# A change to a kernel

A Trainium2 kernel in raw Bass. Each change is traced through the code before it is run; then its result is given, and at the end why.

## The inputs

From the reference program:

~~~python
kernel_name = 'mk_seq_postln_d1_jaxref_r4_a7640d'
_drawn_inputs = setup_inputs
def setup_inputs(seed: int=0):
    np.random.seed(seed)
    _w = jnp.asarray
    def _L0_attn_setup():
        import jax, jax.numpy as jnp
        import numpy as np
        B, S, D, H = (2, 512, 512, 16)
        HD = D // H
        key = jax.random.key(seed)
        kx, kq, kk, kv, ko = jax.random.split(key, 5)
        scale = 1.0 / np.sqrt(D)
        return {'x': jax.random.normal(kx, (B, S, D), dtype=jnp.float32), 'wq': jax.random.normal(kq, (D, D), dtype=jnp.float32) * scale, 'wk': jax.random.normal(kk, (D, D), dtype=jnp.float32) * scale, 'wv': jax.random.normal(kv, (D, D), dtype=jnp.float32) * scale, 'wo': jax.random.normal(ko, (D, D), dtype=jnp.float32) * scale}
    _L0_attn_in = _L0_attn_setup()
    def _L0_ffn_setup():
        import jax, jax.numpy as jnp
        import numpy as np
        RANK = 64
        SCALING = 1.0 / RANK
        TEMPERATURE = 1.0
        key = jax.random.key(seed)
        k_x, k_a, k_b, k_w = jax.random.split(key, 4)
        B_, S, D = (4, 512, 512)
        E, R, O = (8, RANK, 512)
        x = jax.random.normal(k_x, (B_, S, D), dtype=jnp.float32)
        A = jax.random.normal(k_a, (E, R, D), dtype=jnp.float32) * (1.0 / np.sqrt(D))
        Bw = jax.random.normal(k_b, (E, O, R), dtype=jnp.float32) * 0.02
        Wr = jax.random.normal(k_w, (E, D), dtype=jnp.float32) * (1.0 / np.sqrt(D))
        br = jnp.zeros((E,), dtype=jnp.float32)
        return {'x': x, 'A': A, 'B': Bw, 'Wr': Wr, 'br': br}
    _L0_ffn_in = _L0_ffn_setup()
    _d = {'L0_attn_x': _L0_attn_in['x'], 'L0_attn_wq': _L0_attn_in['wq'], 'L0_attn_wk': _L0_attn_in['wk'], 'L0_attn_wv': _L0_attn_in['wv'], 'L0_attn_wo': _L0_attn_in['wo'], 'L0_ffn_A': _L0_ffn_in['A'], 'L0_ffn_B': _L0_ffn_in['B'], 'L0_ffn_Wr': _L0_ffn_in['Wr'], 'L0_ffn_br': _L0_ffn_in['br']}
    _x0 = _d['L0_attn_x']
    _d['L0_attn_x'] = jax.random.normal(jax.random.fold_in(jax.random.key(seed), 1), (4, 1024, 512), dtype=_x0.dtype)
    del _x0
    return _d
def setup_inputs(seed=0):
    import zlib
    import numpy as np
    out = dict(_drawn_inputs(seed))
    spreads = {'L0_ffn_br': (0.0, 0.8)}
    factors = {'L0_ffn_A': 8.0, 'L0_ffn_B': 8.0, 'L0_ffn_Wr': 8.0}
    for name, (base, spread) in spreads.items():
        noise = np.random.default_rng([zlib.crc32(name.encode()), seed]).standard_normal(out[name].shape)
        drawn = base * np.exp(spread * noise) if base else spread * noise
        out[name] = jnp.asarray(drawn.astype(out[name].dtype))
    for name, factor in factors.items():
        out[name] = (out[name] * factor).astype(out[name].dtype)
    return out
~~~

## The kernel

This version passes the check below. Parts that the changes do not touch are left out, as marked.

~~~python
from contextlib import ExitStack
import concourse.bass as bass
from concourse import mybir
def build_attention_lora_moe_block(nc, xT, x, wqT, wkT, wvT, woT, aT, bT, wrT, br, out):
    f32, f32r = mybir.dt.float32, mybir.dt.float32r
    ALU, ACT, AX = mybir.AluOpType, mybir.ActivationFunctionType, mybir.AxisListType
    D, TOK = xT.shape
    B, S, _ = x.shape
    E = br.shape[1]
    R = aT.shape[1] // E
    HD = 32
    H = D // HD
    KT = D // 128
    KB = S // 128
    PAIRS = H // 2
    QUADS = H // 4
    UNITS = 2 * KB
    HALVES = 2 * UNITS
    SLOTS = B * PAIRS
    LAST = SLOTS - 1
    MAXES = 4 * KB
    KS = 3 * HD + 2
    NP, NMX = 6, 3
    LEAD = 4
    MAX_AT = 26
    EPS, SCALING = 1e-5, 1.0 / R
    K_HI, K_LO, Q_HI, Q_LO = range(4)
    QK_OF = ((0, 0), (0, 1), (1, 0), (1, 1))
    FIRST_QK = ((0, 0), (1, 0), (0, 1), (1, 1))
    SLICES = 2 * QUADS
    PASSES = 3
    def piece_of(n):
        b, m = divmod(n, 16)
        if b > 1:
            return b, m % 8 // 2, m % 2, 1 - m // 8
        return (b, m // 4) + (FIRST_QK[m] if n < 4 else QK_OF[m % 4])
    def load_of(n):
        return SLICES + (n - 16) // 2 if n < 32 else n - 16
    def last_of(load):
        return 2 * load + 1 if load < 2 * SLICES else load + 16
    LOADS = load_of(16 * B - 1) + 1
    SHORT = ("t1", "t2", "lg", "xi")
    CHUNKS = {"qk": PASSES * KT, "v": PASSES * KT, "o": KT, "part": KT - 1, "h": PASSES * KT, "z": PASSES * KT, "t1": 1, "t2": 1,
              "lg": 1, "den": 1}
    COST = {"qk": 13, "v": 13, "h": 13, "z": 13, "t1": 24, "t2": 24}
    def cost(kind):
        return COST.get(kind, 48)
    def qks(b, first, n):
        return [("qk", 16 * b + first + m) for m in range(n)]
    def tiles(kind, b, first, n):
        return [(kind, KB * b + first + m) for m in range(n)]
    def expert_pieces(b, fill):
        fill = list(fill)
        some = [(1, 1), (2, 0), (1, 1), (1, 0), (1, 0), (0, 0), (1, 0), (1, 1), (1, 1), (1, 0)] if fill else [(0, 0)] * (KB + 2)
        def take(n, part):
            return [fill.pop(0) for _ in range(some[n][part])]
        at = KB * b
        pieces = take(0, 0) + [("t1", at)] + take(0, 1) + [("lg", at)] + take(1, 0) + [("h", at), ("t1", at + 1)]
        for t in range(KB):
            pieces += ([("z", at + t - 1)] if t else []) + [("t2", at + t)]
            pieces += ([("lg", at + t + 1)] if t + 1 < KB else []) + take(t + 2, 0)
            pieces += ([("h", at + t + 1)] if t + 1 < KB else []) + take(t + 2, 1) + ([("t1", at + t + 2)] if t + 2 < KB else [])
        return pieces + fill + [("z", at + KB - 1)]
    def spread(pieces, rooms):
        size = [cost(kind) * CHUNKS[kind] for kind, _ in pieces]
        total, spent, out, n = sum(size), 0, [], 0
        for room in range(len(rooms)):
            out.append([])
            until = total * sum(rooms[:room + 1]) / sum(rooms)
            while n < len(pieces) and (room + 1 == len(rooms) or spent + size[n] / 2 <= until):
                out[-1].append(pieces[n])
                spent += size[n]
                n += 1
        return out
    PLAN, FROM, TO = {}, {}, {}
    for batch in range(B):
        at, final = PAIRS * batch, batch + 1 == B
        if batch == 0:
            for n in range(3):
                PLAN[at + n] = qks(0, 4 + 4 * n, 4)
            TO[at] = 24
            PLAN[at + 3], FROM[at + 3] = qks(1, 0, 1), 18
            for n in range(3):
                PLAN[at + 4 + n] = qks(1, 1 + 4 * n, 4)
            PLAN[at + 7] = qks(1, 13, 3) + tiles("v", 1, 0, 1)
        else:
            whole = 1 if batch == 1 else 4
            outputs = tiles("o", batch - 1, 0, KB)
            first = 0 if batch == 1 else 2
            PLAN[at] = tiles("v", batch, whole, KB - whole) + outputs[:first]
            PLAN[at + 1] = outputs[first:6 + first]
            fill = qks(batch + 1, 0, 14) if not final else []
            for n, pieces in enumerate(spread(outputs[6 + first:] + expert_pieces(batch - 1, fill), [1] * 5)):
                PLAN[at + 2 + n] = pieces
            if not final:
                TO[at + 7], FROM[at + PAIRS] = 27, 8
            PLAN[at + 7] = tiles("part", 0, 0, 6) if final else qks(batch + 1, 14, 2) + tiles("v", batch + 1, 0, 4)
    OPENING = qks(0, 0, 4) + tiles("v", 0, 0, 6) + [("max_t", 0)] + tiles("v", 0, 6, 2)
    EARLY = {("v", n, PASSES * kt + PASSES - 1): 1 + (n > 2) for n in range(1, 6) for kt in range(KT)}
    FIRST_MAXES = [2 * KB * i + 2 * qb for i in range(2) for qb in range(KB // 2)]
    FIRST_MAXES += [m for m in range(MAXES) if m not in FIRST_MAXES]
    AT, ENDS = {}, {}
    ORDER = [piece for piece in OPENING if piece[0] != "max_t"]
    for s in range(SLOTS):
        chunks = [(kind, n, c) for kind, n in PLAN[s] for c in range(CHUNKS[kind])]
        begin, end, spent, total = FROM.get(s, 0), TO.get(s, HALVES), 0, sum(cost(kind) for kind, _, _ in chunks)
        for kind, n, c in chunks:
            half = HALVES * s + begin + int((end - begin) * (spent + cost(kind) / 2) / total)
            AT.setdefault(half, []).append((kind, n, c))
            if c + 1 == CHUNKS[kind]:
                ENDS.setdefault(half, []).append((kind, n))
            spent += cost(kind)
        ORDER += [piece for piece in PLAN[s] if piece[0] not in SHORT]
    LOAD_X, X_HIGH, X_PASS, X_LOW, KEEP_X, AGAIN_X = {}, {}, {}, {}, {}, {}
    for batch in range(1, B):
        for turn in range(2):
            c = turn if batch == 1 else 1 - turn
            if batch == 1:
                load, first, step = HALVES * 3 + (1, 9)[c], HALVES * 3 + 10 + 7 * c, 1
            elif turn == 0:
                load, first, step = HALVES * (PAIRS * (batch - 1) + 1) + 3, HALVES * (PAIRS * (batch - 1) + 1) + 11, 4
            else:
                load = 1 + max(half for half, done in ENDS.items() if ("qk", 16 * batch + 7) in done)
                first, step = load + 6, 2
            LOAD_X[load] = batch, c
            for kt in range(KT):
                place = first + step * kt
                X_HIGH[place - (batch == 1)] = X_LOW[place + 1] = batch, turn, kt
                if batch == 1:
                    X_PASS[place] = batch, turn, kt
            if batch > 1 and turn == 0:
                KEEP_X[place + 14] = batch
        if batch > 1:
            AGAIN_X[HALVES * PAIRS * batch - 4] = batch
    SPLIT_AT, WR_AT = {"a": HALVES * 4, "b": HALVES * 5 + 28}, HALVES * 2 + 20
    ITEMS, made = {}, MAXES
    for half in range(HALVES * SLOTS):
        s, h = divmod(half, HALVES)
        if s < 2:
            late = 5 * s
            until = MAXES * (s + 1) + min(MAXES, max(0, MAXES * (h + 1 - late) // (MAX_AT - late)))
            if s and h >= MAX_AT:
                until += 2 * (h + 1 - MAX_AT)
        else:
            until = half + 1 + MAXES + 2 * LEAD
        ITEMS[half] = range(made, max(made, min(until, MAXES * SLOTS)))
        made = ITEMS[half].stop
    def second(s):
        return s % 2 == 1 and (s < PAIRS - 1 or s > PAIRS * (B - 1))
    def tail(s):
        return s < PAIRS or s == LAST
    def adds(s):
        return UNITS - 2 - 2 * tail(s)
    ADDS_BEFORE = [sum(adds(q) // (1 + (q == LAST)) for q in range(s)) for s in range(SLOTS + 1)]
    def den_at(s):
        return 6 if tail(s - 1) or s % PAIRS == 0 else 11 if second(s) != second(s - 1) or s % PAIRS == 2 else 3
    def blocks(s, k):
        return ((k - 5) // 2, (k - 3) // 2) if k % 4 == 1 and k >= 5 else ()
    TURNS, TURN, FREES, frees = [], {}, {}, 0
    def next_turn(what):
        TURN[what], FREES[what] = len(TURNS), frees + (what[0] not in SHORT)
        TURNS.append(what)
        return FREES[what]
    for g in range(MAXES):
        frees = next_turn(("max", g))
    frees = next_turn(("max_t", 0))
    for half in range(HALVES * SLOTS):
        s, h = divmod(half, HALVES)
        for g in ITEMS[half]:
            frees = next_turn(("max", g))
        if h == MAX_AT and s < LAST:
            frees = next_turn(("max_t", s + 1))
        if s and h == den_at(s):
            frees = next_turn(("den", s - 1))
        if half in X_PASS:
            batch, turn, kt = X_PASS[half]
            frees = next_turn(("xi", 2 * KT * batch + KT * turn + kt))
        for kind, n, _ in AT.get(half, ()):
            if kind in SHORT:
                frees = next_turn((kind, n))
    FIRST = KB * (B - 1)
    CLOSING = [("part", KB - 2), ("den", LAST), ("part", KB - 1)] + [("o", FIRST + t) for t in range(5)]
    CLOSING += [("t1", FIRST), ("o", FIRST + 5), ("lg", FIRST), ("o", FIRST + 6), ("h", FIRST), ("t1", FIRST + 1), ("o", FIRST + 7)]
    CLOSING += [("lg", FIRST + 1)]
    for t in range(KB):
        CLOSING.append(("t2", FIRST + t))
        if t + 1 < KB:
            CLOSING.append(("h", FIRST + t + 1))
        if t + 2 < KB:
            CLOSING.append(("t1", FIRST + t + 2))
        CLOSING.append(("z", FIRST + t))
        if t + 2 < KB:
            CLOSING.append(("lg", FIRST + t + 2))
    NORM, NORMS = {}, []
    for batch in range(B):
        for kind in ("o", "z"):
            for t in range(0, KB, 2):
                alone = (batch, kind, t) == (B - 1, "z", KB - 2)
                for group in ([(t, 1), (t + 1, 1)] if alone else [(t, 2)]):
                    NORMS.append(group)
                    for m in range(group[1]):
                        NORM[kind, KB * batch + group[0] + m] = len(NORMS) - 1
    def ends(half, kind):
        return [n for k, n in ENDS.get(half, ()) if k == kind]
    ctx = ExitStack()
    with ctx:
        def sb(name, shape, dt=f32):
            return ctx.enter_context(nc.sbuf_tensor(name, shape, dt))
        def twins(name, shape):
            with nc.sbuf_tensor(name + "_f", shape, f32) as plain:
                pass
            return plain, sb(name, shape, f32r)
        def ps(name):
            return ctx.enter_context(nc.psum_tensor(name, [128, 512], f32))
        def sem(name):
            return ctx.enter_context(nc.semaphore(name))
        qk_d = nc.dram_tensor("qk_parts", (B, 4, D, S), f32).ap()
        wqk_d = nc.dram_tensor("wqk_parts", (SLICES, 128, 2, KT * 128), f32).ap()
        wv_d, a_d, b_d = (nc.dram_tensor(n, (128, 2, KT, D), f32).ap() for n in ("wv_parts", "a_parts", "b_parts"))
        x_d = nc.dram_tensor("x_parts", (B - 2, 128, 2, KT, 512), f32).ap()
        den_d = nc.dram_tensor("den_parts", (SLOTS, 4, 512), f32).ap()
        wqk_f, wqk_s = twins("wqk_s", [128, 2, 2, KT, 128])
        (wide_f, wide), (wb_f, wb), wo_s = twins("wide", [128, 2, KT, D]), twins("wb", [128, 2, KT, D]), sb("wo_s", [128, KT, D])
        (wr_f, wr_s), br_s = twins("wr_s", [128, KT, 2, E]), sb("br_s", [128, E])
        xT_f, xT_s = twins("xT_s", [128, 2, KT, 512])
        split = sb("split", [128, 2, 512], f32r)
        stack0, stack1 = sb("stack0", [128, 3, 2, S], f32r), sb("stack1", [128, 2, 2, S], f32r)
        V, P, Psum = sb("V", [128, KB, D]), sb("P", [128, NP, S]), sb("Psum", [128, 2, S])
        attT, attT_s = twins("attT", [128, KT, S])
        pv_s, den_s, spread_s = sb("pv_s", [128, 2, 512]), sb("den_s", [128, 512]), sb("spread_s", [128, 16])
        r, r_s = twins("r", [128, KB, D])
        turned, hm = sb("turned", [128, 4, D], f32r), sb("hm", [128, E * R])
        yT, hmT = turned[:, 0:2, :], turned[:, 2:4, :]
        mxc, mm = sb("mxc", [128, 2, MAXES]), sb("mm", [128, 2, KB])
        mrow = sb("mrow", [2 * KB, 2, 128], f32r)
        ident, ones, rank = sb("ident", [128, 128]), sb("ones", [128, 32]), sb("rank", [128, E])
        mhalf, mone, eps_s, settle = sb("mhalf", [128, 2]), sb("mone", [128, 2]), sb("eps_s", [128, 2]), sb("settle", [128, 1])
        stats, mv = sb("stats", [128, KB, 6]), sb("mv", [128, KB, 2])
        ve, nmean, rstd, nmr = sb("ve", [128, 2]), sb("nmean", [128, 2]), sb("rstd", [128, KB]), sb("nmr", [128, KB])
        lmax, nlmax = sb("lmax", [128, 1]), sb("nlmax", [128, 1])
        logits, lpart, lexp, lsum, lrec = sb("logits", [128, E]), sb("lpart", [128, E]), sb("lexp", [128, E]), sb("lsum", [128, 2]), sb("lrec", [128, 4])
        eq, eqm = sb("eq", [128, E]), sb("eqm", [128, 1])
        sc, mx, w = [ps(f"sc{i}") for i in range(2)], [ps(f"mx{i}") for i in range(NMX)], [ps(f"w{i}") for i in range(2)]
        pv = ps("pv")
        const_ready, ident_zero = sem("const_ready"), sem("ident_zero")
        x_loaded, r_loaded = [sem(f"x_loaded{i}") for i in range(2)], sem("r_loaded")
        x_hi, xi_ready, x_lo = sem("x_hi"), sem("xi_ready"), sem("x_lo")
        raw_loaded, slice_hi, slice_lo, slices_stored = [sem(f"raw_loaded{i}") for i in range(3)], sem("slice_hi"), sem("slice_lo"), sem("slices_stored")
        wqk_loaded = [sem(f"wqk_loaded{i}") for i in range(2)]
        wv_raw, wv_hi, wv_lo, wv_stored, wv_loaded = (sem(n) for n in ("wv_raw", "wv_hi", "wv_lo", "wv_stored", "wv_loaded"))
        tail_loaded, wo_loaded, wr_hi, wr_lo = sem("tail_loaded"), sem("wo_loaded"), sem("wr_hi"), sem("wr_lo")
        ab_raw, ab_hi, ab_lo, ab_stored = sem("ab_raw"), sem("ab_hi"), sem("ab_lo"), sem("ab_stored")
        a_loaded, b_loaded = sem("a_loaded"), sem("b_loaded")
        x_kept, x_again = sem("x_kept"), sem("x_again")
        yT_hi, hmT_hi = sem("yT_hi"), sem("hmT_hi")
        qk_ready, hi_done, lo_done, qk_stored = sem("qk_ready"), sem("hi_done"), sem("lo_done"), [sem(f"qk_stored{i}") for i in range(2)]
        v_ready, v_done = sem("v_ready"), sem("v_done")
        loaded0, loaded1 = [sem(f"loaded0_{i}") for i in range(3)], [sem(f"loaded1_{i}") for i in range(2)]
        first_half = [sem(f"first_half{i}") for i in range(2)]
        m_loaded = sem("m_loaded")
        mx_ready, mx_done, comb_done = sem("mx_ready"), sem("mx_done"), sem("comb_done")
        mt_ready, mhi_done = sem("mt_ready"), sem("mhi_done")
        sc_ready, exp_done, pv_done, pv_copied = sem("sc_ready"), sem("exp_done"), sem("pv_done"), sem("pv_copied")
        add_done, last_added, den_done = sem("add_done"), sem("last_added"), sem("den_done")
        den_spread, rec_done, rec_stored, rden_loaded = sem("den_spread"), sem("rec_done"), sem("rec_stored"), sem("rden_loaded")
        norm_done = sem("norm_done")
        part_ready, part_added, o_ready, o_added = sem("part_ready"), sem("part_added"), sem("o_ready"), sem("o_added")
        stats_done, mv_done, dev_step, nmr_done = sem("stats_done"), sem("mv_done"), sem("dev_step"), sem("nmr_done")
        y_done, t1_ready, yT_done = sem("y_done"), sem("t1_ready"), sem("yT_done")
        lg_ready, bias_done, eq_done, h_ready = sem("lg_ready"), sem("bias_done"), sem("eq_done"), sem("h_ready")
        lmax_done, lexp_done, eqm_done, lrec_done, hm_done = (sem(n) for n in ("lmax_done", "lexp_done", "eqm_done", "lrec_done", "hm_done"))
        t2_ready, hmT_done, z_ready, z_added = sem("t2_ready"), sem("hmT_done"), sem("z_ready"), sem("z_added")
        out_done, out_stored = sem("out_done"), sem("out_stored")
        FREED_BY = {"qk": lo_done, "v": v_done, "o": o_added, "part": part_added, "h": hm_done, "z": z_added, "t1": yT_done,
                    "t2": hmT_done, "lg": eq_done, "xi": x_lo}
        BANK, BEFORE = {}, {}
        for n, piece in enumerate(ORDER):
            BANK[piece], BEFORE[piece] = w[n % 2], ORDER[n - 2] if n > 1 else None
        for turn, piece in enumerate(TURNS):
            BANK[piece] = mx[turn % NMX]
        ring = [w[len(ORDER) % 2], mx[0], mx[1], mx[2], sc[0], sc[1], w[1 - len(ORDER) % 2]]
        for n, piece in enumerate(CLOSING):
            late = CLOSING[n - 7] if n > 6 else ORDER[-2] if n == 0 else ORDER[-1] if n == 6 else None
            BANK["last", piece], BEFORE["last", piece] = ring[n % 7], late
        def stack(q, i):
            return (stack0[:, q % 3, :, :], stack1[:, q % 2, :, :])[i]
        def tokens(tensor, b, t, n):
            return tensor.rearrange("b s d -> (b s) d")[S * b + 128 * t:S * b + 128 * (t + n), :] \
                .rearrange("(t p) d -> p t d", p=128)
        x_tail = xT_f[:, :, :, :].rearrange("p a k d -> p (a k) d")
        att_parts = attT_s[:, :, :].rearrange("p k t -> p (k t)")
        def sums(s):
            if not second(s):
                return Psum[:, :, :]
            if s < PAIRS:
                return wo_s[:, :, :].rearrange("p (i a) d -> p i (a d)", i=2)
            return wqk_f[:, :, :, :, :].rearrange("p i a k n -> p i (a k n)")
        def raw_slice(j, place):
            g, kind = j // 2, j % 2
            return place[:, KT * kind:KT * kind + KT, 128 * g:128 * g + 128]
        def slice_parts(j):
            if j < 2:
                return [wqk_s[:, j, n, :, :] for n in range(2)]
            return [att_parts[:, 512 * j:512 * j + 512].rearrange("p (k n) -> p k n", n=128), raw_slice(j, r_s)]
        def parts(n):
            return yT if n < 16 and n % 2 else split
        def x_half(b, c):
            return (wb_f, wb) if b < 2 and c else (xT_f, xT_s)
        def res(b):
            return x_tail if b + 1 == B else r[:, :, :]
        def den_half(s):
            return HALVES * (s + 1) + den_at(s + 1)
        def norm_half(s):
            return HALVES * (s + 2) + 4 if s and s % PAIRS == 0 else den_half(s) + 13
        def summed(v):
            p, k = divmod(v, UNITS)
            if p == LAST:
                return (add_done, last_added)[k % 2], (ADDS_BEFORE[p] if k % 2 == 0 else 0) + max(k // 2, 1)
            return add_done, ADDS_BEFORE[p] + (k if k < 2 else k - 2) + 1
        CONSTS = 4 + 3 + E
        block = ctx.enter_context(nc.Block())
        @block.sync
        def _(sp):
            xT_v = xT.rearrange("(k p) t -> p k t", p=128)
            def load_raw(n, part):
                for kind, source in enumerate((wqT, wkT)):
                    sp.dma_start(r[:, KT * kind:KT * kind + KT, part], source.rearrange("(k p) n -> p k n", p=128)[:, :, part]) \
                        .then_inc(raw_loaded[n], 16)
            def store_slice(j):
                sp.wait_ge(slice_lo, j + 1)
                for n, half in enumerate(slice_parts(j)):
                    sp.dma_start(wqk_d[j, :, n, :].rearrange("p (k n) -> p k n", n=128), half.bitcast(f32)).then_inc(slices_stored, 16)
            def load_weights(j):
                sp.wait_ge(slices_stored, 32 * SLICES)
                sp.wait_ge(qk_ready, 4 if j < SLICES + 2 else last_of(j - 2) + 1)
                sp.dma_start(wqk_s[:, j % 2, :, :, :].bitcast(f32).rearrange("p a k n -> p (a k n)"),
                             wqk_d[j % SLICES].rearrange("p a n -> p (a n)")).then_inc(wqk_loaded[j % 2], 16)
            def store_wv():
                sp.wait_ge(wv_lo, KT)
                sp.dma_start(wv_d, wide[:, :, :, :].bitcast(f32)).then_inc(wv_stored, 16)
            def load_wo():
                sp.wait_ge(den_done, PAIRS - 2)
                sp.dma_start(wo_s[:, :, :], woT.rearrange("(k p) n -> p k n", p=128)).then_inc(wo_loaded, 16)
            def store_qk(n):
                b, g, kind, c = piece_of(n)
                hi = (Q_HI, K_HI)[kind]
                sp.wait_ge(lo_done, n + 1)
                sp.dma_start(qk_d[b, hi:hi + 2, 128 * g:128 * g + 128, 512 * c:512 * c + 512].rearrange("l d t -> d l t"),
                             parts(n)[:, :, :].bitcast(f32)).then_inc(qk_stored[n % 2], 16)
            def load_parts(q, i, at, signal):
                b, h = q // PAIRS, 2 * (q % PAIRS) + i
                for n, (k_part, q_part) in enumerate(((K_HI, Q_HI), (K_LO, Q_HI), (K_HI, Q_LO))):
                    sp.dma_start(stack(q, i)[HD * n:HD * n + HD, :, at].bitcast(f32),
                                 qk_d[b, k_part:q_part + 1:q_part - k_part, HD * h:HD * h + HD, at].rearrange("s d t -> d s t")) \
                        .then_inc(signal, 16)
            def load_first(c):
                for stored in qk_stored:
                    sp.wait_ge(stored, 16 * (c + 1))
                for i in range(2):
                    load_parts(0, i, slice(512 * c, 512 * c + 512), (loaded0[0], loaded1[0])[i] if c else first_half[i])
            def load_stack(q, i):
                b, g = q // PAIRS, q % PAIRS // 2
                for stored in qk_stored:
                    sp.wait_ge(stored, 16 * (8 * b + (2 * g + 2 if b < 2 else g + 5)))
                free = q - (3, 2)[i]
                if free >= 0:
                    sp.wait_ge(sc_ready, HALVES * (free + 1))
                load_parts(q, i, slice(0, S), (loaded0[q % 3], loaded1[q % 2])[i])
            def load_max(q):
                sp.wait_ge(mx_done, FREES["max_t", q])
                for i in range(2):
                    for a in range(2):
                        sp.dma_start(stack(q, i)[3 * HD + a:3 * HD + a + 1, 1, :].bitcast(f32).rearrange("a (r t) -> a r t", t=128),
                                     mrow[KB * i:KB * i + KB, a, :].bitcast(f32)).then_inc(m_loaded, 16)
            def spread_den(s):
                sp.wait_ge(mx_done, FREES["den", s])
                if s:
                    sp.wait_ge(rec_done, s)
                for j in range(4):
                    sp.dma_start(spread_s[HD * j:HD * j + HD, :], den_s[HD * j:HD * j + 1, :].rearrange("a (r t) -> a r t", t=16)) \
                        .then_inc(den_spread, 16)
            def store_rec(s):
                sp.wait_ge(rec_done, s + 1)
                sp.dma_start(den_d[s].rearrange("j (r t) -> (j r) t", t=16), spread_s[:, :]).then_inc(rec_stored, 16)
            def load_rden(s):
                sp.wait_ge(rec_stored, 16 * (s + 1))
                for j in range(4):
                    sp.dma_start(den_s[HD * j:HD * j + HD, :], den_d[s, j:j + 1, :].to_broadcast([HD, 512])).then_inc(rden_loaded, 16)
            def store(b, t, n=2):
                sp.wait_ge(out_done, KB * b + t + n)
                sp.dma_start(tokens(out, b, t, n), res(b)[:, t:t + n, :]).then_inc(out_stored, 16)
# ... lines 392 to 436 left out
        def _(pool):
# ... lines 438 to 496 left out
            def x_low(b, turn, kt):
                pool.wait_ge(x_hi, 2 * KT * b + KT * turn + kt + 1)
                pool.tensor_tensor(xT_s[:, 1, kt, :], xT_f[:, 1, kt, :], xT_s[:, 0, kt, :].bitcast(f32), ALU.subtract).then_inc(x_lo, 1)
            def ab_low(n, kt):
                pool.wait_ge(ab_hi, KT * n + kt + 1)
                pool.tensor_tensor(r_s[:, KT + kt, :], r[:, KT + kt, :], r_s[:, kt, :].bitcast(f32), ALU.subtract).then_inc(ab_lo, 1)
            added = deviations = 0
            for half in range(HALVES * SLOTS):
                s, h = divmod(half, HALVES)
                for kind in ("o", "z"):
                    for n in ends(half - 2, kind):
                        if n % 2:
                            deviation(NORM[kind, n])
                            deviations += 1
                for back in (1, 2):
                    if s >= back and norm_half(s - back) == half:
                        normalise(s - back, added, deviations)
                if h % 2 and 2 <= h // 2 < adds(s) + 2 and (s < LAST or h % 4 == 1):
                    add(s, h // 2)
# ... lines 516 to 518 left out
                if half == WR_AT + 1:
                    pool.wait_ge(wr_hi, 1)
                    pool.tensor_tensor(wr_s[:, :, 1, :], wr_f[:, :, 1, :], wr_s[:, :, 0, :].bitcast(f32), ALU.subtract).then_inc(wr_lo, 1)
                for n, place in enumerate(SPLIT_AT.values()):
                    if half in range(place + 4, place + 4 + 4 * KT, 4):
                        ab_low(n, (half - place) // 4 - 1)
# ... lines 525 to 527 left out
        def _(pe):
            def take_turn(what):
                turn = TURN[what]
                if turn >= NMX:
                    old, n = TURNS[turn - NMX]
                    if old in SHORT:
                        pe.wait_ge(FREED_BY[old], n + 1)
                    else:
                        pe.wait_ge(mx_done, FREES[old, n])
                return BANK[what]
            def begin(piece, last):
                if not last and piece[0] in SHORT:
                    return take_turn(piece)
                late = BEFORE["last", piece] if last else BEFORE[piece]
                if late and late[0] == "den":
                    pe.wait_ge(rec_done, LAST + 4)
                elif late:
                    pe.wait_ge(FREED_BY[late[0]], late[1] + 1)
                return BANK["last", piece] if last else BANK[piece]
            def one_of_three(bank, weights, moving, c):
                i, j = ((0, 0), (0, 1), (1, 0))[c % PASSES]
                return pe.matmul(bank, weights[i], moving[j], start=(c == 0), stop=(c == PASSES * KT - 1))
            def qk(n, c, bank):
                kt, (b, g, kind, half) = c // PASSES, piece_of(n)
                x_parts = x_half(b, half)[1]
                if c % PASSES == 0 and (b == 0 or kt == 0):
                    turn = half if b < 2 else 1 - half
                    pe.wait_ge(x_lo, 2 * KT * b + KT * turn + (KT if b else kt + 1))
# ... lines 556 to 564 left out
                done = one_of_three(bank[:, :], weights, [x_parts[:, i, kt, :] for i in range(2)], c)
                if c == PASSES * KT - 1:
                    done.then_inc(qk_ready, 1)
            def v(n, c, bank):
                kt, (b, kb) = c // PASSES, divmod(n, KB)
                half, at = kb // 4, slice(128 * (kb % 4), 128 * (kb % 4) + 128)
                x_parts = x_half(b, half)[1]
                if c == 0:
# ... lines 573 to 576 left out
                    if b > 1:
                        pe.wait_ge(wv_loaded, 16 * (b - 1))
                if n == 0 and c % PASSES == 0:
                    pe.wait_ge(wv_lo, kt + 1)
                done = one_of_three(bank[:, :], [x_parts[:, i, kt, at] for i in range(2)], [wide[:, i, kt, :] for i in range(2)], c)
                if c == PASSES * KT - 1:
                    done.then_inc(v_ready, 1)
            def o(n, kt, bank, only=False):
                t = n % KB
                if kt == 0 and n == 0:
                    pe.wait_ge(wo_loaded, 16)
                if t == 0:
                    pe.wait_ge(norm_done, 2 * PAIRS * (n // KB + 1))
                done = pe.matmul(bank[:, :], attT[:, kt, 128 * t:128 * t + 128], wo_s[:, kt, :],
                                 start=(kt == 0 or only), stop=(kt == KT - 1))
                if kt == KT - 1:
                    done.then_inc(o_ready, 1)
            def part(t, kt, bank):
                if t == 0 and kt == 0:
                    pe.wait_ge(norm_done, 2 * (SLOTS - 2))
                done = pe.matmul(bank[:, :], attT[:, kt, 128 * t:128 * t + 128], wo_s[:, kt, :],
                                 start=(kt == 0), stop=(kt == KT - 2))
                if kt == KT - 2:
                    done.then_inc(part_ready, 1)
            def t1(n, _, bank):
                pe.wait_ge(y_done, n + 1)
                for kt in range(KT):
                    done = pe.transpose(bank[:, 128 * kt:128 * kt + 128], res(n // KB)[:, n % KB, 128 * kt:128 * kt + 128], ident[:, :])
                done.then_inc(t1_ready, 1)
            def lg(n, _, bank):
                pe.wait_ge(yT_done, n + 1)
                if n == 0:
                    pe.wait_ge(wr_lo, 1)
                for kt in range(KT):
                    for i in range(2):
                        columns = (2 - i) * E
                        done = pe.matmul(bank[:, 0:columns], yT[:, i, 128 * kt:128 * kt + 128],
                                         wr_s[:, kt, :, :].rearrange("p a e -> p (a e)")[:, 0:columns],
                                         start=(kt == 0 and i == 0), stop=(kt == KT - 1 and i == 1))
                done.then_inc(lg_ready, 1)
            def h(n, c, bank):
                kt, at = c // PASSES, slice(128 * (c // PASSES), 128 * (c // PASSES) + 128)
                if c == 0:
                    pe.wait_ge(yT_done, n + 1)
                    pe.wait_ge(a_loaded, 16 * min(n // KB + 1, B - 1))
                done = one_of_three(bank[:, :], [yT[:, i, at] for i in range(2)], [wide[:, i, kt, :] for i in range(2)], c)
                if c == PASSES * KT - 1:
                    done.then_inc(h_ready, 1)
            def t2(n, _, bank):
                pe.wait_ge(hm_done, n + 1)
                for kt in range(KT):
                    done = pe.transpose(bank[:, 128 * kt:128 * kt + 128], hm[:, 128 * kt:128 * kt + 128], ident[:, :])
                done.then_inc(t2_ready, 1)
            def z(n, c, bank):
                kt, at = c // PASSES, slice(128 * (c // PASSES), 128 * (c // PASSES) + 128)
                if c == 0:
                    pe.wait_ge(hmT_done, n + 1)
                    pe.wait_ge(b_loaded, 16)
                done = one_of_three(bank[:, :], [hmT[:, i, at] for i in range(2)], [wb[:, i, kt, :] for i in range(2)], c)
                if c == PASSES * KT - 1:
                    done.then_inc(z_ready, 1)
            def den(s, _, bank=None):
# ... lines 639 to 651 left out
            def max_t(q):
                pe.wait_ge(comb_done, q + 1)
                bank = take_turn(("max_t", q))
                pe.transpose(bank[0:2 * KB, 0:128], mm[:, :, :].rearrange("p i a -> p (i a)"), ident[:, :]).then_inc(mt_ready, 1)
            def xi(b, c, kt):
                bank = take_turn(("xi", 2 * KT * b + KT * c + kt))
                pe.wait_ge(x_loaded[c], 16 * (b + 1))
                pe.matmul(bank[:, :], ident[:, :], x_half(b, c)[0][:, 1, kt, :], start=True, stop=True).then_inc(xi_ready, 1)
            KIND = {"qk": qk, "v": v, "o": o, "part": part, "t1": t1, "lg": lg, "h": h, "t2": t2, "z": z, "den": den}
# ... lines 661 to 672 left out
            def score(unit, c):
                s, k = divmod(unit, UNITS)
                kb, i = k // 2, k % 2
                if k == 0 and c == 0:
                    pe.wait_ge(m_loaded, 64 * (s + 1))
                if unit:
                    pe.wait_ge(exp_done, 2 * unit + c - 1)
                pe.matmul(sc[c][:, :], stack(s, i)[0:KS, 0, 128 * kb:128 * kb + 128],
                          stack(s, i)[0:KS, 1, 512 * c:512 * c + 512], start=True, stop=True).then_inc(sc_ready, 1)
# ... lines 682 to 696 left out
            for piece in OPENING:
# ... lines 698 to 701 left out
                bank = begin(piece, False)
                for c in range(CHUNKS[kind]):
                    KIND[kind](n, c, bank)
                    for _ in range(EARLY.get((kind, n, c), 0)):
                        max_item(next(early))
            for half in range(HALVES * SLOTS):
# ... lines 708 to 723 left out
                if half in X_PASS:
                    xi(*X_PASS[half])
                for kind, n, chunk in AT.get(half, ()):
                    bank = begin((kind, n), False) if chunk == 0 else BANK[kind, n]
                    KIND[kind](n, chunk, bank)
            for kb in blocks(LAST, UNITS + 1):
                out_block(LAST, kb)
            pe.wait_ge(exp_done, 2 * UNITS * SLOTS)
            pe.wait_ge(mx_done, max(FREES.values()))
            for piece in CLOSING:
# ... lines 734 to 737 left out
                else:
                    for c in range(CHUNKS[kind]):
                        KIND[kind](n, c, bank)
        @block.scalar
        def _(act):
            for kind, source in enumerate((wqT, wkT)):
                act.dma_start(r[:, KT * kind:KT * kind + KT, 0:128], source.rearrange("(k p) n -> p k n", p=128)[:, :, 0:128]) \
                    .then_inc(raw_loaded[0], 16)
            xT_w = xT.rearrange("(k p) t -> p k t", p=128)
            def load_x(b, c):
                if b > 1 and c == 0:
                    act.wait_ge(x_kept, 16 * (b - 1))
                    act.wait_ge(qk_ready, 16 * b + 8)
                elif b:
                    act.wait_ge(qk_ready, 16 * b)
                    act.wait_ge(v_ready, KB * b)
                act.dma_start(x_half(b, c)[0][:, 1, :, :], xT_w[:, :, S * b + 512 * c:S * b + 512 * c + 512]).then_inc(x_loaded[c], 16)
            def keep_x(b):
                act.wait_ge(x_lo, 2 * KT * b + KT)
                act.dma_start(x_d[b - 2], xT_s[:, :, :, :].bitcast(f32)).then_inc(x_kept, 16)
            def again_x(b):
                act.wait_ge(qk_ready, 16 * (b + 1))
                act.wait_ge(v_ready, KB * b + KB // 2)
                act.dma_start(xT_s[:, :, :, :].bitcast(f32), x_d[b - 2]).then_inc(x_again, 16)
            def load_raw_ab(n):
                act.wait_ge(slices_stored, 32 * SLICES)
                act.wait_ge(qk_ready, 16)
                if n:
                    act.wait_ge(ab_stored, 16)
                act.dma_start(r[:, KT:2 * KT, :], (aT, bT)[n].rearrange("(k p) n -> p k n", p=128)).then_inc(ab_raw, 16)
            def store_ab(n):
                act.wait_ge(ab_lo, KT * (n + 1))
                act.dma_start((a_d, b_d)[n].rearrange("p a k d -> p (a k) d"), r_s[:, :, :].bitcast(f32)).then_inc(ab_stored, 16)
            def load_res(b):
                if b + 1 == B:
                    act.wait_ge(qk_ready, 16 * B)
                    act.wait_ge(v_ready, KB * B)
                elif b:
                    act.wait_ge(out_stored, 64 * b)
                else:
                    act.wait_ge(qk_ready, 16)
                    act.wait_ge(ab_stored, 32)
                act.dma_start(res(b), tokens(x, b, 0, KB)).then_inc(r_loaded, 16)
            def load_ab(b):
                act.wait_ge(v_ready, KB * (b + 1))
                act.wait_ge(ab_stored, 32)
                if b == 1:
                    act.wait_ge(wv_stored, 16)
                act.dma_start(wide[:, :, :, :].bitcast(f32), a_d).then_inc(a_loaded, 16)
                if b == 1:
                    act.wait_ge(qk_ready, 32)
                    act.dma_start(wb[:, :, :, :].bitcast(f32), b_d).then_inc(b_loaded, 16)
            def load_wv(b):
                act.wait_ge(h_ready, KB * (b - 1))
                act.dma_start(wide[:, :, :, :].bitcast(f32), wv_d).then_inc(wv_loaded, 16)
            def x_high(b, turn, kt):
                c = turn if b < 2 else 1 - turn
                plain, rounded = x_half(b, c)
                act.wait_ge(x_loaded[c], 16 * (b + 1))
                act.activation(rounded[:, 0, kt, :], plain[:, 1, kt, :], ACT.Copy).then_inc(x_hi, 1)
            def ab_high(n, kt):
                act.wait_ge(ab_raw, 16 * (n + 1))
                act.activation(r_s[:, kt, :], r[:, KT + kt, :], ACT.Copy).then_inc(ab_hi, 1)
            def slice_high(j):
                act.wait_ge(raw_loaded[min(j // 2, 2)], 32)
                act.activation(slice_parts(j)[0], raw_slice(j, r), ACT.Copy).then_inc(slice_hi, 1)
            def wv_high(kt):
                act.wait_ge(wv_raw, 16)
                act.activation(wide[:, 0, kt, :], wide_f[:, 1, kt, :], ACT.Copy).then_inc(wv_hi, 1)
            def exp(unit, c):
                if c == 0 and unit >= NP:
                    old, k = divmod(unit - NP, UNITS)
                    act.wait_ge(pv_done, (unit - NP) // 2 + 1)
                    if k < adds(old) + 2:
                        act.wait_ge(*summed(unit - NP))
                    else:
                        act.wait_ge(den_done, old + 1)
                act.wait_ge(sc_ready, 2 * unit + c + 1)
                act.activation(P[:, unit % NP, 512 * c:512 * c + 512], sc[c][:, :], ACT.Exp).then_inc(exp_done, 1)
            def hi_part(n):
                act.wait_ge(qk_ready, n + 1)
                before = n - (2 if n < 16 else 1)
                if before == 15:
                    act.wait_ge(qk_stored[0], 16 * 8)
                if before >= 0:
                    act.wait_ge(qk_stored[before % 2], 16 * (before // 2 + 1))
                act.activation(parts(n)[:, 0, :], BANK["qk", n][:, :], ACT.Copy).then_inc(hi_done, 1)
            def copy_v(n):
                act.wait_ge(v_ready, n + 1)
                if n >= KB:
                    act.wait_ge(pv_done, KB * (PAIRS * (n // KB) - 1) + n % KB + 1)
                act.activation(V[:, n % KB, :], BANK["v", n][:, :], ACT.Copy).then_inc(v_done, 1)
            def copy_out(s):
                act.wait_ge(pv_done, KB * (s + 1))
                if s > 1:
                    act.wait_ge(norm_done, 2 * (s - 1))
                act.activation(pv_s[:, s % 2, :], pv[:, :], ACT.Copy).then_inc(pv_copied, 1)
            def copy_max(q):
                act.wait_ge(mt_ready, q + 1)
                if q:
                    act.wait_ge(m_loaded, 64 * q)
                act.activation(mrow[:, 0, :], BANK["max_t", q][0:2 * KB, 0:128], ACT.Copy).then_inc(mhi_done, 1)
            def copy_yT(n, bank):
                act.wait_ge(t1_ready, n + 1)
                if n:
                    act.wait_ge(h_ready, n)
                act.activation(yT[:, 0, :], bank[:, :], ACT.Copy).then_inc(yT_hi, 1)
            def copy_hmT(n, bank):
                act.wait_ge(t2_ready, n + 1)
                if n:
                    act.wait_ge(z_ready, n)
                act.activation(hmT[:, 0, :], bank[:, :], ACT.Copy, scale=SCALING).then_inc(hmT_hi, 1)
            def softmax_sum(n):
                act.wait_ge(eq_done, n + 1)
                if n > 1:
                    act.wait_ge(lrec_done, n - 1)
                act.activation(lexp[:, :], logits[:, :], ACT.Exp, bias=nlmax[:, :], accum_out=lsum[:, n % 2:n % 2 + 1]).then_inc(lexp_done, 1)
            def layer_norm(kind, n):
                b, t = divmod(n, KB)
                act.wait_ge(nmr_done, NORM[kind, n] + 1)
                act.activation(res(b)[:, t, :], res(b)[:, t, :], ACT.Identity, bias=nmr[:, t:t + 1],
                               scale=rstd[:, t:t + 1]).then_inc(out_done if kind == "z" else y_done, 1)
# ... lines 860 to 885 left out
            for half in range(HALVES * SLOTS):
# ... lines 887 to 902 left out
                if half in AGAIN_X:
                    again_x(AGAIN_X[half])
                for n, place in enumerate(SPLIT_AT.values()):
                    if half == place - 8:
                        load_raw_ab(n)
                    if half == place + 38:
                        store_ab(n)
                if half % HALVES == MAX_AT and s < LAST:
                    copy_max(s + 1)
                for n in ends(half - 4, "lg"):
                    softmax_sum(n)
                if c == 1 and k == 1 and s:
                    copy_out(s - 1)
                for kind, n in ENDS.get(half, ()):
# ... lines 917 to 920 left out
                    elif kind == "t1":
                        copy_yT(n, BANK[kind, n])
                    elif kind == "t2":
                        copy_hmT(n, BANK[kind, n])
                if half in X_HIGH:
                    x_high(*X_HIGH[half])
                if half == WR_AT:
                    act.wait_ge(tail_loaded, 32)
                    act.activation(wr_s[:, :, 0, :], wr_f[:, :, 1, :], ACT.Copy).then_inc(wr_hi, 1)
                for n, place in enumerate(SPLIT_AT.values()):
                    if half in range(place, place + 4 * KT, 4):
                        ab_high(n, (half - place) // 4)
# ... lines 933 to 938 left out
            for kind, n in CLOSING:
                t = n % KB
                if kind == "t1":
# ... lines 942 to 944 left out
                    copy_yT(n, BANK["last", (kind, n)])
                elif kind == "lg":
                    softmax_sum(n)
                elif kind == "t2":
                    copy_hmT(n, BANK["last", (kind, n)])
                    if t in (3, 5, 7):
# ... lines 951 to 955 left out
        def _(dve):
            def max_item(g):
                q, m = divmod(g, MAXES)
                at = m if q else FIRST_MAXES[m]
                dve.wait_ge(mx_ready, g + 1)
                dve.tensor_reduce(mxc[:, q % 2, at:at + 1], BANK["max", g][:, :], AX.X, ALU.max).then_inc(mx_done, 1)
                if m == MAXES - 1:
                    dve.wait_ge(mx_done, FREES["max", g])
                    if q:
                        dve.wait_ge(mt_ready, q)
                    dve.tensor_reduce(mm[:, :, :], mxc[:, q % 2, :].rearrange("p (i a c) -> p i a c", i=2, c=2), AX.X,
                                      ALU.max, negate=True).then_inc(comb_done, 1)
            def max_lo(q):
                dve.wait_ge(mhi_done, q + 1)
                dve.tensor_tensor(mrow[:, 1, :], BANK["max_t", q][0:2 * KB, 0:128], mrow[:, 0, :].bitcast(f32),
                                  ALU.subtract).then_inc(mx_done, 1)
            def x_low(c, kt):
                plain, rounded = x_half(0, c)
                dve.wait_ge(x_hi, KT * c + kt + 1)
                dve.tensor_tensor(rounded[:, 1, kt, :], plain[:, 1, kt, :], rounded[:, 0, kt, :].bitcast(f32), ALU.subtract).then_inc(x_lo, 1)
            def x_low_passed(b, c, kt):
                n, rounded = 2 * KT * b + KT * c + kt, x_half(b, c)[1]
                dve.wait_ge(x_hi, n + 1)
                dve.wait_ge(xi_ready, n - 2 * KT + 1)
                dve.tensor_tensor(rounded[:, 1, kt, :], BANK["xi", n][:, :], rounded[:, 0, kt, :].bitcast(f32), ALU.subtract).then_inc(x_lo, 1)
            def yT_low(n, bank):
                dve.wait_ge(yT_hi, n + 1)
                dve.tensor_tensor(yT[:, 1, :], bank[:, :], yT[:, 0, :].bitcast(f32), ALU.subtract).then_inc(yT_done, 1)
            def hmT_low(n, bank):
                dve.wait_ge(hmT_hi, n + 1)
                dve.scalar_tensor_tensor(out=hmT[:, 1, :], in0=bank[:, :], scalar=SCALING, in1=hmT[:, 0, :].bitcast(f32),
                                         op0=ALU.mult, op1=ALU.subtract).then_inc(hmT_done, 1)
            def slice_low(j):
                high, low = slice_parts(j)
                dve.wait_ge(slice_hi, j + 1)
                dve.tensor_tensor(low, raw_slice(j, r), high.bitcast(f32), ALU.subtract).then_inc(slice_lo, 1)
            def wv_low(kt):
                dve.wait_ge(wv_hi, kt + 1)
                dve.tensor_tensor(wide[:, 1, kt, :], wide_f[:, 1, kt, :], wide[:, 0, kt, :].bitcast(f32), ALU.subtract).then_inc(wv_lo, 1)
            def copy_den(s):
                dve.wait_ge(den_done, s + 1)
                if s:
                    dve.wait_ge(norm_done, 2 * s)
                dve.tensor_copy(den_s[:, :], BANK["den", s][:, :]).then_inc(mx_done, 1)
            def lo_part(n):
                dve.wait_ge(hi_done, n + 1)
                dve.tensor_tensor(parts(n)[:, 1, :], BANK["qk", n][:, :], parts(n)[:, 0, :].bitcast(f32),
                                  ALU.subtract).then_inc(lo_done, 1)
            def reciprocal(s):
                dve.wait_ge(den_spread, 64 * (s + 1))
                if s:
                    dve.wait_ge(rec_stored, 16 * s)
                dve.reciprocal(spread_s[:, :], spread_s[:, :]).then_inc(rec_done, 1)
            def last_add(k):
                unit = UNITS * LAST + k
                before = [q for q in range(LAST) if second(q) == second(LAST)]
                dve.wait_ge(exp_done, 2 * unit + 2)
                if k == 3:
                    dve.wait_ge(den_done, before[-1] + 1)
                    dve.tensor_tensor(sums(LAST)[:, 1, :], P[:, (unit - 2) % NP, :], P[:, unit % NP, :], ALU.add).then_inc(last_added, 1)
                else:
                    dve.wait_ge(last_added, k // 2 - 1)
                    dve.tensor_tensor(sums(LAST)[:, 1, :], sums(LAST)[:, 1, :], P[:, unit % NP, :], ALU.add).then_inc(last_added, 1)
            def last_normalise(c, bank):
                p = PAIRS - 1
                if c == 0:
                    dve.wait_ge(den_done, SLOTS)
                    dve.wait_ge(norm_done, 2 * LAST)
                    for n in range(4):
                        dve.reciprocal(den_s[:, 128 * n:128 * n + 128], bank[:, 128 * n:128 * n + 128]).then_inc(rec_done, 1)
                    dve.wait_ge(rec_done, LAST + 4)
                    dve.wait_ge(pv_copied, SLOTS)
                dve.tensor_tensor(attT[64 * (p % 2):64 * (p % 2) + 64, p // 2, 512 * c:512 * c + 512],
                                  pv_s[64 * c:64 * c + 64, LAST % 2, :], den_s[64 * c:64 * c + 64, :], ALU.mult).then_inc(norm_done, 1)
# ... lines 1030 to 1040 left out
            def add_part(t, bank):
                dve.wait_ge(r_loaded, 16 * B)
                dve.wait_ge(part_ready, t + 1)
                dve.tensor_tensor(res(B - 1)[:, t, :], bank[:, :], res(B - 1)[:, t, :], ALU.add).then_inc(part_added, 1)
            def add_attention(n, bank):
                b, t = divmod(n, KB)
                dve.wait_ge(r_loaded, 16 * (b + 1))
                dve.wait_ge(o_ready, n + 1)
                dve.tensor_tensor(res(b)[:, t, :], bank[:, :], res(b)[:, t, :], ALU.add).then_inc(o_added, 1)
                dve.wait_ge(o_added, n + 1)
                statistics("o", n)
            def add_experts(n, bank):
                b, t = divmod(n, KB)
                dve.wait_ge(z_ready, n + 1)
                dve.wait_ge(lrec_done, n + 1)
                dve.scalar_tensor_tensor(out=res(b)[:, t, :], in0=bank[:, :], scalar=lrec[:, n % 4:n % 4 + 1], in1=res(b)[:, t, :],
                                         op0=ALU.mult, op1=ALU.add).then_inc(z_added, 1)
                dve.wait_ge(z_added, n + 1)
                statistics("z", n)
# ... lines 1060 to 1079 left out
            def inverse_sum(n):
                dve.wait_ge(lexp_done, n + 1)
                if n > 3:
                    dve.wait_ge(z_added, n - 3)
                dve.reciprocal(lrec[:, n % 4:n % 4 + 1], lsum[:, n % 2:n % 2 + 1]).then_inc(lrec_done, 1)
            def masked(n, bank):
                dve.wait_ge(h_ready, n + 1)
                if n:
                    dve.wait_ge(t2_ready, n)
                dve.wait_ge(eqm_done, n + 1)
                dve.scalar_tensor_tensor(out=hm[:, :].rearrange("p (e r) -> p e r", e=E),
                                         in0=eq[:, :].unsqueeze(2).to_broadcast([128, E, R]), scalar=eqm[:, :],
                                         in1=bank[:, :].rearrange("p (e r) -> p e r", e=E),
                                         op0=ALU.is_equal, op1=ALU.mult).then_inc(hm_done, 1)
# ... lines 1094 to 1114 left out
            for n in range(1, 6):
                for c in range(CHUNKS["v"]):
                    for _ in range(EARLY.get(("v", n, c), 0)):
                        max_item(next(early))
# ... lines 1119 to 1123 left out
            for half in range(HALVES * SLOTS):
                s, h = divmod(half, HALVES)
                for kind, n in ENDS.get(half - 1, ()):
                    if kind == "t1":
                        yT_low(n, BANK[kind, n])
                    elif kind == "t2":
                        hmT_low(n, BANK[kind, n])
                for g in ITEMS[half]:
# ... lines 1132 to 1136 left out
                for kind, n in ENDS.get(half - 1, ()):
# ... lines 1138 to 1144 left out
                    elif kind == "z":
                        add_experts(n, bank)
                    elif kind == "lg":
                        largest_logit(n, bank)
                    elif kind == "h":
                        masked(n, bank)
                if s and h == den_at(s):
                    copy_den(s - 1)
                for n in ends(half - 6, "lg"):
                    inverse_sum(n)
                if s and h == den_at(s) + 7:
# ... lines 1156 to 1160 left out
            for kind, n in CLOSING:
# ... lines 1162 to 1169 left out
                elif kind == "t1":
                    yT_low(n, bank)
                elif kind == "lg":
                    largest_logit(n, bank)
                elif kind == "h":
                    inverse_sum(n)
                    masked(n, bank)
                elif kind == "t2":
                    hmT_low(n, bank)
                elif kind == "z":
                    add_experts(n, bank)
def kernel(L0_attn_x, L0_attn_wq, L0_attn_wk, L0_attn_wv, L0_attn_wo, L0_ffn_A, L0_ffn_B, L0_ffn_Wr, L0_ffn_br):
# ... lines 1182 to 1200 left out
    args = [nc.dram_tensor(n, a.shape, mybir.dt.from_np(a.dtype), kind="ExternalInput").ap() for n, a in arrays.items()]
    out = nc.dram_tensor("out", x.shape, mybir.dt.float32, kind="ExternalOutput").ap()
# ... lines 1203 to 1206 left out
~~~

## The check

Each version is built for the chip and then run in the instruction-level simulator with its race detector on. The run must end, and the outputs must be finite and agree with the reference within bounds. A version can fail by a data race, a semaphore race, a deadlock, NaN or inf, wrong values, a read of memory that it has not written, or a refusal by the build. The simulator fills memory that was never written with NaN and refuses most reads of bytes that still belong to an earlier tile.

## Change 1, to the kernel above

~~~diff
--- before.py
+++ after.py
@@ -101,8 +101,14 @@
     FIRST_MAXES += [m for m in range(MAXES) if m not in FIRST_MAXES]
     AT, ENDS = {}, {}
     ORDER = [piece for piece in OPENING if piece[0] != "max_t"]
+    def apart(chunks):
+        back = PASSES * KT // 2
+        for at in [at for at, (kind, _, _) in enumerate(chunks) if kind == "t2"]:
+            if at >= back and {kind for kind, _, _ in chunks[at - back:at]} == {"z"}:
+                chunks.insert(at - back, chunks.pop(at))
+        return chunks
     for s in range(SLOTS):
-        chunks = [(kind, n, c) for kind, n in PLAN[s] for c in range(CHUNKS[kind])]
+        chunks = apart([(kind, n, c) for kind, n in PLAN[s] for c in range(CHUNKS[kind])])
         begin, end, spent, total = FROM.get(s, 0), TO.get(s, HALVES), 0, sum(cost(kind) for kind, _, _ in chunks)
         for kind, n, c in chunks:
             half = HALVES * s + begin + int((end - begin) * (spent + cost(kind) / 2) / total)
~~~

### Trace

1. The diff, hunk by hunk.
 - It adds `apart(chunks)`, with `back = PASSES * KT // 2` = 3·4//2 = 6. A `t2` chunk whose preceding six chunks are all `z` is inserted six places earlier.
 - `chunks = apart([...])` replaces the plain list for every slot, which alters `AT` and `ENDS`, and through `AT` also `TURNS`, `TURN`, `FREES` and the `mx` banks. No buffer, semaphore or shape is new.

2. Constants: x is (4, 1024, 512), so B=4, D=512, KT=4, KB=8, PAIRS=8, UNITS=16, HALVES=32, SLOTS=32. `expert_pieces` places `("z", at+t-1)` directly before `("t2", at+t)`. Twelve z chunks become z[0..5], t2, z[6..11] where both fall in one slot. A t2 that opens a slot stays put.

3. Is bank ownership still consistent? `TURNS` is built by walking `AT` after the move, and PE walks the same `AT`. z stays in its `w` bank, with `start=(c == 0)`, while t2 writes an `mx` bank. The start flag clears bits only in the bank it writes, by the Trainium skill's PSUM page, so the interleaved t2 leaves z's sum alone. `ORDER` uses `PLAN` and is unchanged. This closes.

4. Is hmT overwritten while z still reads it? z(n-1) now reads `hmT` after t2(n) is issued. `copy_hmT` has `if n: act.wait_ge(z_ready, n)`, which holds until z(n-1) ends. The data hazard closes there. The same wait now points at PE work issued after t2(n), so the remaining question is: can PE reach the end of z(n-1) while ACT stands at that wait?

5. What PE needs from ACT. `score` has `pe.wait_ge(exp_done, 2 * unit + c - 1)`: score number x needs exps 0..x-2. ACT is one in-order queue, and `copy_hmT` is called in the half where t2 ends, so later exps wait behind it. PE also needs turns: `take_turn` for turn T+3 waits on t2's `FREED_BY`, `hmT_done`. That comes from `hmT_low`, which waits on `hmT_hi`, which comes from `copy_hmT`. With one max item per half from slot 2 (`until = half + 1 + MAXES + 2 * LEAD`), T+3 is at the latest the max item three halves after t2. A gap of three halves or more between t2 and z's last chunk is therefore suspect.

6. Slot 11, first moved case. Batch 1 pieces total 2·192 + 8·408 + 14·156 = 5832, or 1166.4 per slot. Slot 10 ends at 1236 after h(0), and slot 11 runs 1236..2364, cost 1128. z(0) starts at 588 and t2(1) is centred at 678: int(32·678/1128) = 19. z(0)'s last chunk is centred at 761.5, giving 21. The gap is two: max items at halves 20 and 21 take T+1 and T+2, and score 21 needs exp 19. By this count it proceeds.

7. Slot 12 runs 2364..3516, cost 1152, 36 per half.
 - z(1)/t2(2): centres 197.5 and 114, halves 5 and 3, again a gap of two.
 - z(2)/t2(3): z starts at 588, t2 centre 678 gives half 18, z's last chunk at 761.5 gives half 21. The gap is three.

 In absolute halves, t2(3) is at 402 and z(2) ends at 405. ACT at 402 stands at `act.wait_ge(z_ready, 3)`, with at most exps 0..402 done, `exp_done` = 403. PE's score 405 (unit 202, c=1) needs 404. Independently, max turns at 403, 404, 405 are T+1, T+2, T+3, and T+3 needs `hmT_done` 4. DVE stands in `hmT_low(3)` at half 403.

8. Could the left-out bodies dissolve this? `max_item` on PE and the half-loop's score call are partly left out, so how far PE runs scores relative to z chunks is not shown. The turn cycle rests on `TURNS` and `take_turn`, which are printed. Slot 27 is a wider case: batch 3 has no fill, total 3264. The slot costs 636, with t2(18) at half int(32·342/636) = 17 and the last chunk of z(17) at int(32·425.5/636) = 21. The gap of four exceeds the three-bank ring and the score lead alike.

9. The earlier form had z end before t2 on PE, so `z_ready, n` was met by work already issued ahead. No other increment supplies `z_ready`: only z's last chunk does.

10. Weighing: memory and banks stay guarded. The ring z(2) end → PE score or max turn → exp or `hmT_done` → `copy_hmT(3)` → `z_ready` 3 holds on every schedule, since queues are in order. The forecast is a hang, probably first in slot 12.

Verdict before the run: it deadlocks (chance of passing: 4 in 100).

### Result

The version deadlocked.

~~~text
DeadlockException: Deadlock detected!
simulate(): machine quiescent with 23 timeline(s) still parked — deadlock:
  core 0 I-14022: parked on SemWait { wait: SyncWait { sync_type: semaphore, id: 189, ant_name: Some("z_ready"), wait_mode: sem_ge_imm, wait_value: Some(3), wait_reg: None }, receive_overhead_ns: 8 }
  core 0 I-17877: parked on SemWait { wait: SyncWait { sync_type: semaphore, id: 134, ant_name: Some("hmT_hi"), wait_mode: sem_ge_imm, wait_value: Some(4), wait_reg: None }, receive_overhead_ns: 7 }
  core 0 I-1985: parked on SemWait { wait: SyncWait { sync_type: semaphore, id: 156, ant_name: Some("exp_done"), wait_mode: sem_ge_imm, wait_value: Some(404), wait_reg: None }, receive_overhead_ns: 8 }
  core 0 I-631: parked on SemWait { wait: SyncWait { sync_type: semaphore, id: 151, ant_name: Some("mx_done"), wait_mode: sem_ge_imm, wait_value: Some(477), wait_reg: None }, receive_overhead_ns: 0 }
[cut]
~~~

## Trying a fix

Steps 5, 7 and 10 found it: the `z_ready` 3 wait is `copy_hmT(3)`, `hmT_hi` 4 is `hmT_low(3)`, and `exp_done` 404 is PE's score 405. The line at fault is `back = PASSES * KT // 2`; the gap must stay within two halves.

~~~diff
--- before.py
+++ after.py
@@ -103,5 +103,5 @@
     ORDER = [piece for piece in OPENING if piece[0] != "max_t"]
     def apart(chunks):
-        back = PASSES * KT // 2
+        back = KT // 2
         for at in [at for at, (kind, _, _) in enumerate(chunks) if kind == "t2"]:
             if at >= back and {kind for kind, _, _ in chunks[at - back:at]} == {"z"}:
~~~

Two z chunks still follow t2, so centres lie 31.5 apart. Slots 10 to 14 and 18 to 22 cost at least 1008, giving gaps of at most one half. The cheapest, slot 29 at 588, gives halves 17 and 19; slots 27 and 28 also reach two, with no den or max_t turn inside. Gaps of two passed in slots 11 and 12. Left-out waits on PE are the remaining risk. Chance of passing: 88 in 100.

The patched version passed the check.

The run ended, as expected of gaps of at most two halves with no `den` or `max_t` turn inside: PE then reaches the end of z without passing the blocked score or bank turn; the patched version was not run on a chip. The patch cures the fault, giving up four of six overlapped z chunks. The bound could also be tested in halves where `AT` is built. "`exp_done` 404 is PE's score 405" is not shown: the value fits that score, but the message names no queue. Pool's `add` of unit 201 would wait for 404 as well if it waits as the printed `last_add` does, for `2 * unit + 2`; its body is left out. The waits for `z_ready` 3 and `hmT_hi` 4 are the ones that the printed code ties to ACT and DVE.

## Why change 1 failed

The rule comes from the code: an in-order queue must not wait for an increment that another queue can issue only after passing a wait on the first queue's later work.

Before the change all of z(n-1) stood ahead of t2(n) on PE, so the increment that `act.wait_ge(z_ready, n)` needs was already issued.

A chip would be expected to hang too (not run): the Trainium skill calls ScalarE and VectorE strict FIFO and keeps matmuls in program order.

The trace in hindsight. Step 5's one max item per half does not hold in the first four halves of slot 2, nor after half 983, but it holds in slot 12. Steps 4, 5 and 7 decided it, and the recount agrees: 32·678/1152 gives 18 and 32·761.5/1152 gives 21.

Step 8 left open where the left-out loop calls the score; the printed end of PE's loop puts the `AT` chunks last in each half, after any score there. The message does not show whether PE stopped at the score or in `take_turn`.

Slot 27 was not reached in the failing run. In the patched version its t2 falls at half 19 and its z ends at half 21, a gap of two in place of four, and that run ended.

To carry over. When a piece is moved ahead of part of another on an in-order engine, find each wait in its consumer that needs the overtaken piece to finish, then count whether the engine can reach that finish (scores against `exp_done`, bank turns) while the consumer's queue stands still.
